# A change to a kernel

A Trainium2 kernel in raw Bass. Each change is traced through the code before it is run; then its result is given, and at the end why.

## The inputs

From the reference program:

~~~python
kernel_name = 'mk_seq_preln_d1_jaxref_r8_e2c8a8'
~~~

The reference program's inputs, by name, type and shape:

~~~text
L0_attn_x: float32 [8, 256, 128]
L0_attn_Wqkv: float32 [3072, 128]
L0_attn_bqkv: float32 [3072]
L0_attn_Wout: float32 [128, 1024]
L0_attn_bout: float32 [128]
L0_attn_rel_k_emb: float32 [129, 64]
L0_attn_rel_v_emb: float32 [129, 64]
L0_attn_alphas_raw: float32 [3, 16]
L0_ffn_base_w: float32 [128, 128]
L0_ffn_base_b: float32 [128]
L0_ffn_lora_A: float32 [128, 8]
L0_ffn_lora_B: float32 [8, 8, 128]
L0_ffn_router_w: float32 [8, 128]
L0_ffn_router_b: float32 [8]
~~~

## The kernel

This version passes the check below. Parts that the changes do not touch are left out, as marked.

~~~python
import numpy as np
import concourse.bass as bass
from concourse import mybir
from contextlib import ExitStack
def preln_attention_ffn(nc: bass.Bass, x_d, wqkv_d, bqkv_d, wout_d, bout_d, relk_d, relv_d, relvc_d, alphas_d,
                        wffn_d, bffn_d, lorab_d, out_d):
    f32, bf16 = mybir.dt.float32, mybir.dt.bfloat16
    ALU, ACT = mybir.AluOpType, mybir.ActivationFunctionType
    AX = mybir.AxisListType
    B, N, DIM = x_d.shape
    P = 128
    VOCAB, DH = relv_d.shape
    MAXREL = (VOCAB - 1) // 2
    NP = wqkv_d.shape[1] // (3 * P)
    ORDER = alphas_d.shape[1] // NP
    TOPK = 32
    ROUNDS = TOPK // 8
    SCALE = DH ** -0.5
    E_ = 8
    R_ = lorab_d.shape[0] // E_
    SCALING = 16 / R_
    EPS = 1e-5
    T = N // P
    TILES = B * T
    PAIRS = B * NP
    HEADS = 2 * PAIRS
    LOW = -3.0e38
    PENALTY = 1.0e30
    STEEP = 2.0 ** 64
    WIN = 192
    FILL = MAXREL - 1
    DYN = P + FILL
    ROW = 2 * DYN + P
    LEFT = MAXREL
    AROW = 2 * WIN + 2 * MAXREL
    FFN = DIM + E_ + R_
    DRING = 4
    band_d = [nc.dram_tensor(f"band_scratch{i}", (P, 2 * ROW), f32).ap() for i in range(2)]
    diag_d = [nc.dram_tensor(f"diag_scratch{i}", (P, AROW), f32).ap() for i in range(DRING)]
    ctx = ExitStack()
    with ctx:
        def sb(name, shape, dt=f32):
            return ctx.enter_context(nc.sbuf_tensor(name, shape, dt))
        def sem(name):
            return ctx.enter_context(nc.semaphore(name))
# ... lines 46 to 77 left out
        skew = [sb(f"skew{i}", [P, 2, T, WIN]) for i in range(2)]
        s_sb = [sb(f"s_sb{i}", [P, T, N]) for i in range(4)]
        top8 = [sb(f"top8_{i}", [P, T, TOPK]) for i in range(2)]
        work = [sb(f"work{t}", [P, 2, N]) for t in range(T)]
        pen = [sb(f"pen{i}", [P, T, N]) for i in range(2)]
        nmax = [sb(f"nmax{i}", [P, T]) for i in range(2)]
        limit = [sb(f"limit{i}", [P, T]) for i in range(2)]
        rsum = [sb(f"rsum{i}", [P, T]) for i in range(2)]
        rinv = [sb(f"rinv{i}", [P, T]) for i in range(2)]
        a_sb = [sb(f"a_sb{i}", [P, T, N]) for i in range(3)]
        aT = [sb(f"aT{i}", [P, 2, T, N]) for i in range(4)]
        clip = [sb(f"clip{i}", [P, 2, T, MAXREL]) for i in range(2)]
        diag = [sb(f"diag{i}", [P, 2, T, P]) for i in range(2)]
        diagT = [sb(f"diagT{i}", [P, 2, T, P]) for i in range(2)]
        r1T = [sb(f"r1T{i}", [P, N]) for i in range(3)]
# ... lines 93 to 105 left out
        def pb(name):
            return ctx.enter_context(nc.psum_tensor(name, [P, 512], f32))
# ... lines 108 to 116 left out
        relk_in, cols_in, w_in, w_in2, late_in, wout_in, ffn_in = (
            sem(n) for n in ("relk_in", "cols_in", "w_in", "w_in2", "late_in", "wout_in", "ffn_in"))
        made, scratch_zero = sem("made"), sem("scratch_zero")
        relk_done, cols_done, relv_done = sem("relk_done"), sem("cols_done"), sem("relv_done")
        alpha_exp, alpha_done, wk_done = sem("alpha_exp"), sem("alpha_done"), sem("wk_done")
# ... lines 122 to 124 left out
        p_ready, band_saved, band_filled = sem("p_ready"), sem("band_saved"), sem("band_filled")
        band_out = [sem(f"band_out{i}") for i in range(4)]
        skew_in = [sem(f"skew_in{i}") for i in range(4)]
        s_ready, s_saved, s_added = sem("s_ready"), sem("s_saved"), sem("s_added")
        top_step, nmax_done = sem("top_step"), sem("nmax_done")
        limit_done, ramp_done, pen_added = sem("limit_done"), sem("ramp_done"), sem("pen_added")
        exp_done, rinv_done, normed = sem("exp_done"), sem("rinv_done"), sem("normed")
        diag_out = [sem(f"diag_out{i}") for i in range(DRING)]
        diag_in = [sem(f"diag_in{i}") for i in range(DRING)]
        t_ready, t_saved = sem("t_ready"), sem("t_saved")
        g_ready, g_saved, clipped = sem("g_ready"), sem("g_saved"), sem("clipped")
        v_ready, v_saved = sem("v_ready"), sem("v_saved")
        r1_ready, r2_ready, r3_ready = sem("r1_ready"), sem("r2_ready"), sem("r3_ready")
# ... lines 138 to 148 left out
        def on(p):
            return 0 <= p < PAIRS
        def past(p):
            return min(p + 1, PAIRS)
        def reach(eng, semaphore, value):
            if value > 0:
                eng.wait_ge(semaphore, value)
        def ring(eng, semaphores, i):
            if i >= 0:
                eng.wait_ge(semaphores[i % len(semaphores)], 16 * (i // len(semaphores) + 1))
        SLOTS = range(-3, PAIRS + 4)
        MADE = 1 + 1 + 1 + 4 + 1 + 1 + 1
        DONE = TILES - T
        GROUPS = TILES // 4
        @block.sync
        def _(sp):
            for g in range(GROUPS):
                sp.dma_start(x_sb[:, 4 * g:4 * g + 4, :], x_d[2 * g:2 * g + 2].rearrange("b (t p) d -> p (b t) d", p=P)
                             ).then_inc(x_in[g], 16)
                if g == 0:
                    sp.dma_start(wqkv[:, 0:2, :], wqkv_d[:, 0:2 * 3 * P].rearrange("p (h c) -> p h c", h=2)).then_inc(w_in, 16)
            sp.dma_start(wqkv[:, 2:NP, :], wqkv_d[:, 2 * 3 * P:].rearrange("p (h c) -> p h c", h=NP - 2)).then_inc(w_in2, 16)
            sp.wait_ge(made, MADE)
            for i in range(2):
                dst = bass.AP(band_d[i].tensor, DYN, [[2 * ROW, P], [ROW, 2], [1, P]])
                sp.dma_start(dst, zeros[:, 0:2 * P].rearrange("p (h c) -> p h c", h=2)).then_inc(scratch_zero, 16)
            for dst, src in ((relvc[0:DH, :], relvc_d), (relvc[DH:P, :], relvc_d),
                             (relv[:, 0, :], relv_d[0:P, :]), (relv[:, 1, :], relv_d[1:VOCAB, :]),
# ... lines 177 to 179 left out
                             (al[DH:P], alphas_d[1:2, :].rearrange("o (h c) -> o h c", h=NP).to_broadcast([DH, NP, ORDER]))):
                sp.dma_start(dst, src).then_inc(late_in, 16)
            sp.wait_ge(scratch_zero, 16 * 2)
            def load_wout():
                for dst, src in ((wout[:], wout_d.rearrange("(h p) n -> p h n", p=P)), (bout[:], bout_d.to_broadcast([P, DIM]))):
                    sp.dma_start(dst, src).then_inc(wout_in, 16)
                for i in range(DRING):
                    dst = bass.AP(diag_d[i].tensor, 0, [[AROW, P], [LEFT + 2 * WIN, 2], [1, LEFT]])
                    sp.dma_start(dst, zeros[:, 0:2 * LEFT].rearrange("p (h c) -> p h c", h=2)).then_inc(scratch_zero, 16)
            def load_ffn():
                for dst, src in ((wffn[:], wffn_d), (bffn[:, 0:DIM + E_], bffn_d.to_broadcast([P, DIM + E_])),
                                 (lorab[0:E_ * R_, :], lorab_d), (lorab[E_ * R_:P, :], lorab_d)):
                    sp.dma_start(dst, src).then_inc(ffn_in, 16)
            def send_a(g):
                sp.wait_ge(normed, T * (g + 1))
                if g < DRING:
                    sp.wait_ge(scratch_zero, 16 * (2 + DRING))
                ring(sp, diag_in, g - DRING)
                src = bass.AP(a_sb[g % 3][:].tensor, 0, [[T * N, P], [N + MAXREL, T], [1, WIN]])
                dst = bass.AP(diag_d[g % DRING].tensor, LEFT, [[AROW, P], [WIN, T], [1, WIN]])
                sp.dma_start(dst, src).then_inc(diag_out[g % DRING], 16)
            def fetch_diagonals(g):
                p = g // 2
                ring(sp, diag_out, g)
                reach(sp, g_ready, p - 1)
                src = bass.AP(diag_d[g % DRING].tensor, 0, [[AROW + 1, P], [LEFT + WIN + 1, T], [1, P]])
                sp.dma_start(diag[p % 2][:, g % 2, :, :], src).then_inc(diag_in[g % DRING], 16)
            def slot(q):
                if on(q + 1):
                    p = q + 1
                    reach(sp, s_added, 2 * (p - 1))
                    for h in range(2):
                        ring(sp, band_out, 2 * p + h)
                        src = bass.AP(band_d[p % 2].tensor, h * ROW + P - 1, [[2 * ROW - 1, P], [DYN, T], [1, WIN]])
                        sp.dma_start(skew[p % 2][:, h, :, :], src).then_inc(skew_in[(2 * p + h) % 4], 16)
                if on(q - 1):
                    send_a(2 * q - 2)
                    fetch_diagonals(2 * q - 2)
                if on(q + 2):
                    p = q + 2
                    for h in range(2):
                        sp.wait_ge(band_filled, p + 1)
                        ring(sp, skew_in, 2 * p + h - 4)
                        dst = bass.AP(band_d[p % 2].tensor, h * ROW, [[2 * ROW, P], [DYN + P, T], [1, DYN]])
                        sp.dma_start(dst, band[p % 2][:, h, :].rearrange("p (t c) -> p t c", t=T)
                                     ).then_inc(band_out[(2 * p + h) % 4], 16)
                if on(q - 1):
                    send_a(2 * q - 1)
                    fetch_diagonals(2 * q - 1)
            for q in SLOTS:
                slot(q)
                if q == -1:
                    load_wout()
                if q == 2:
                    load_ffn()
            for i, (a, e) in enumerate(((0, 4), (4, B - 1), (B - 1, B))):
                sp.wait_ge(o_done, T * (i + 1))
                sp.dma_start(out_d[a:e].rearrange("b (t p) d -> p (b t) d", p=P), o_sb[:, T * a:T * e, :]).then_inc(out_sent, 16)
            sp.wait_ge(out_sent, 48)
        @block.gpsimd
        def _(pool):
            nc.gpsimd.memset(ones[:], 1.0).then_inc(made, 1)
            nc.gpsimd.memset(zeros[:], 0.0).then_inc(made, 1)
            pool.wait_ge(made, 2)
            nc.gpsimd.affine_select(out=ident[:], in_=ones[:], compare_op=ALU.is_equal, fill=0.0, base=0,
                                    pattern=[[-1, P]], channel_multiplier=1).then_inc(made, 1)
            for h in range(2):
                nc.gpsimd.affine_select(out=mask[:, h, 0, :], in_=ones[:, 0:MAXREL], compare_op=ALU.is_ge, fill=0.0,
                                        base=-1, pattern=[[1, MAXREL]], channel_multiplier=-1).then_inc(made, 1)
                nc.gpsimd.affine_select(out=mask[:, h, 1, :], in_=ones[:, 0:MAXREL], compare_op=ALU.is_ge, fill=0.0,
                                        base=-1 - MAXREL, pattern=[[-1, MAXREL]], channel_multiplier=1).then_inc(made, 1)
            pool.wait_ge(made, 7)
            nc.gpsimd.tensor_scalar(mask[:, :, 1, :], mask[:, :, 1, :], -1.0, 1.0, ALU.mult, ALU.mult).then_inc(made, 1)
            nc.gpsimd.memset(bffn[:, DIM + E_:FFN], 0.0).then_inc(made, 1)
            nc.gpsimd.memset(warm[:], 1.0).then_inc(made, 1)
            def add_skew(g):
                p = g // 2
                ring(pool, skew_in, g)
                pool.wait_ge(s_saved, g + 1)
                near = bass.AP(s_sb[g % 4][:].tensor, 0, [[T * N, P], [N + MAXREL, T], [1, WIN]])
                nc.gpsimd.tensor_tensor(near, near, skew[p % 2][:, g % 2, :, :], ALU.add).then_inc(s_added, 1)
            def negative_max(g):
                pool.wait_ge(top_step, 14 * g + 2)
                reach(pool, exp_done, T * (g - 1))
                nc.gpsimd.tensor_scalar(nmax[g % 2][:], top8[g % 2][:, :, 0], -1.0, 1.0, ALU.mult,
                                        ALU.mult).then_inc(nmax_done, 1)
            def scale_limit(g):
                pool.wait_ge(top_step, 14 * (g + 1))
                reach(pool, ramp_done, T * (g - 1))
                nc.gpsimd.tensor_scalar(limit[g % 2][:], top8[g % 2][:, :, TOPK - 1], STEEP, 1.0, ALU.mult,
                                        ALU.mult).then_inc(limit_done, 1)
            def fill_band(p):
                pool.wait_ge(band_saved, 2 * (p + 1))
                edges = bass.AP(band[p % 2][:].tensor, FILL, [[2 * T * DYN, P], [T * DYN, 2], [2 * P - 1, 2], [0, FILL]])
                beyond = bass.AP(band[p % 2][:].tensor, 0, [[2 * T * DYN, P], [T * DYN, 2], [FILL + 2 * P, 2], [1, FILL]])
                nc.gpsimd.tensor_scalar(beyond, edges, 1.0, 1.0, ALU.mult, ALU.mult).then_inc(band_filled, 1)
            def add_penalty(g):
                pool.wait_ge(ramp_done, T * (g + 1))
                nc.gpsimd.tensor_tensor(s_sb[g % 4][:], s_sb[g % 4][:], pen[g % 2][:], ALU.subtract).then_inc(pen_added, 1)
            def normalise(g):
                pool.wait_ge(rinv_done, g + 1)
                for t in range(T):
                    nc.gpsimd.tensor_scalar(a_sb[g % 3][:, t, :], a_sb[g % 3][:, t, :], rinv[g % 2][:, t:t + 1], 1.0,
                                            ALU.mult, ALU.mult).then_inc(normed, 1)
            def clip_block(p):
                pool.wait_ge(t_saved, 2 * p + 2)
                reach(pool, r1_ready, 2 * (p - 1))
                src = bass.AP(aT[p % 4][:].tensor, MAXREL, [[2 * T * N, P], [T * N, 2], [N + MAXREL, T], [1, MAXREL]])
                nc.gpsimd.tensor_tensor(clip[p % 2][:], src, mask[:], ALU.mult).then_inc(clipped, 1)
            def scale_wout(hp, a, e):
                pool.wait_ge(alpha_done, 1)
                pool.wait_ge(wout_in, 16 * 2)
                for i in range(a, e):
                    nc.gpsimd.tensor_scalar(wk[:, i, hp, :], wout[:, hp, :], al[:, hp, i:i + 1], 1.0, ALU.mult,
                                            ALU.mult).then_inc(wk_done, 1)
            def slot(q):
                if on(q - 1):
                    scale_limit(2 * q - 1)
                if on(q - 2):
                    clip_block(q - 2)
                if on(q):
                    negative_max(2 * q)
                if on(q - 1):
                    add_penalty(2 * q - 1)
                if on(q + 2):
                    fill_band(q + 2)
                if on(q):
                    add_skew(2 * q + 1)
                if on(q - 1):
                    normalise(2 * q - 1)
                if on(q):
                    scale_limit(2 * q)
                    negative_max(2 * q + 1)
                if 1 <= q <= NP:
                    scale_wout(q - 1, 0, 2)
                if on(q):
                    add_penalty(2 * q)
                if on(q + 1):
                    add_skew(2 * q + 2)
                if 1 <= q <= NP:
                    scale_wout(q - 1, 2, ORDER)
                if on(q):
                    normalise(2 * q)
            def add_base(i, a, e):
                pool.wait_ge(f_saved, e // T)
                if i == 2:
                    pool.wait_ge(z_done, 1)
                pool.wait_ge(y_done, e // T)
                nc.gpsimd.tensor_tensor(y_sb[:, a:e, :], y_sb[:, a:e, :], ffn[:, a:e, 0:DIM], ALU.add).then_inc(by_done, 1)
            for q in range(-3, PAIRS - 1):
                slot(q)
            q = PAIRS - 1
            scale_limit(2 * q - 1)
            clip_block(q - 2)
            negative_max(2 * q)
            add_penalty(2 * q - 1)
            add_skew(2 * q + 1)
            normalise(2 * q - 1)
            scale_limit(2 * q)
            negative_max(2 * q + 1)
            add_penalty(2 * q)
            normalise(2 * q)
            clip_block(q - 1)
            clip_block(q)
            for i, (a, e) in enumerate(((0, 4), (4, 8), (8, DONE), (DONE, TILES))):
                add_base(i, a, e)
        @block.scalar
        def _(act):
            for dst, src, semaphore in ((relk[0:DH, :], relk_d, relk_in), (relk[DH:P, :], relk_d, relk_in),
                                        (bqkv[:], bqkv_d.rearrange("p (h c) -> p h c", h=NP), cols_in)):
                act.dma_start(dst, src).then_inc(semaphore, 16)
            act.wait_ge(var_done, 1)
            nc.scalar.activation(std[:, 0:4], mv[:, 0:4, 1], ACT.Sqrt).then_inc(std_done, 1)
            def save_xnT(g):
                act.wait_ge(xnT_ready, g + 1)
                nc.scalar.copy(xnT[:, g * 4 * P:(g + 1) * 4 * P], ps_y[:]).then_inc(xnT_saved, 1)
            def save_aT(g):
                p = g // 2
                act.wait_ge(t_ready, g + 1)
                reach(act, r3_ready, 2 * (p - 3))
                nc.scalar.copy(aT[p % 4][:, g % 2, :, :].rearrange("p c n -> p (c n)"), ps_a[:]).then_inc(t_saved, 1)
            def ramp(g):
                act.wait_ge(limit_done, g + 1)
                reach(act, pen_added, g - 1)
                for t in range(T):
                    nc.scalar.activation(pen[g % 2][:, t, :], s_sb[g % 4][:, t, :], ACT.Relu, bias=limit[g % 2][:, t:t + 1],
                                         scale=-STEEP).then_inc(ramp_done, 1)
            def exponent(g):
                act.wait_ge(pen_added, g + 1)
                act.wait_ge(nmax_done, g + 1)
                reach(act, t_ready, g - 2)
                ring(act, diag_out, g - 3)
                reach(act, rinv_done, g - 1)
                for t in range(T):
                    nc.scalar.activation(a_sb[g % 3][:, t, :], s_sb[g % 4][:, t, :], ACT.Exp, bias=nmax[g % 2][:, t:t + 1],
                                         scale=1.0, accum_out=rsum[g % 2][:, t:t + 1]).then_inc(exp_done, 1)
            def save_queries(p):
                hp = p % NP
                if p == 0:
                    act.wait_ge(q0_ready, 1)
                else:
                    act.wait_ge(qk_ready, p + 1)
                reach(act, s_ready, 2 * (p - 2))
                nc.scalar.activation(q_sb[p % 3][:], ps_qk[:, 0:N], ACT.Identity, bias=bqkv[:, hp, 0:1],
                                     scale=1.0).then_inc(qk_saved, 1)
                if p == 0:
                    act.wait_ge(qk_ready, 1)
                ps_k = ps_a[:, 0:N] if p == 0 else ps_qk[:, N:2 * N]
                nc.scalar.activation(k_sb[p % 3][:], ps_k, ACT.Identity, bias=kcol[:, hp:hp + 1],
                                     scale=SCALE).then_inc(qk_saved, 1)
            def save_band(p):
                for h in range(2):
                    ring(act, band_out, 2 * p + h - 4)
                    act.wait_ge(p_ready, 2 * p + h + 1)
                    nc.scalar.copy(band[p % 2][:, h, FILL:FILL + 2 * P], ps_p[h][:, 0:2 * P]).then_inc(band_saved, 1)
            def save_scores(p):
                for h in range(2):
                    act.wait_ge(s_ready, 2 * p + h + 1)
                    reach(act, exp_done, T * (2 * p + h - 3))
                    nc.scalar.copy(s_sb[(2 * p + h) % 4][:].rearrange("p t n -> p (t n)"), ps_s[h][:]).then_inc(s_saved, 1)
            def save_diagonals(p):
                act.wait_ge(g_ready, p + 1)
                reach(act, r1_ready, 2 * (p - 1))
                nc.scalar.copy(diagT[p % 2][:].rearrange("p h t n -> p (h t n)"), ps_d[:]).then_inc(g_saved, 1)
            def save_values(p):
                act.wait_ge(v_ready, p + 1)
                reach(act, r1_ready, 2 * (p - 1))
                nc.scalar.copy(v_sb[p % 2][:].rearrange("p t d -> p (t d)"), ps_v[:, 0:N]).then_inc(v_saved, 1)
            def save_first(p):
                hp = p % NP
                act.wait_ge(r1_ready, 2 * p + 2)
                reach(act, proj_done, p - 2)
                for t in range(T):
                    nc.scalar.activation(r1T[p % 3][:, t * P:(t + 1) * P], ps_r1[:, t * P:(t + 1) * P], ACT.Identity,
                                         bias=rcol[:, hp, t:t + 1], scale=1.0).then_inc(r1_saved, 1)
            def save_second(p):
                act.wait_ge(r2_ready, 2 * p + 2)
                reach(act, proj_done, p - 1)
                nc.scalar.copy(r2T[p % 2][:], ps_r2[:, 0:N]).then_inc(r2_saved, 1)
            def save_third(p):
                act.wait_ge(r3_ready, 2 * p + 2)
                reach(act, proj_done, p - 1)
                nc.scalar.copy(r3T[p % 2][:], ps_r3[:, 0:N]).then_inc(r3_saved, 1)
            def save_rows(q):
                i = q - 2
                a, e = (0 if on(q - 2) else 1), (2 if on(q - 3) else 1)
                act.wait_ge(rows_ready, i + 1)
                reach(act, r2_ready, 2 * (i - 1))
                reach(act, r3_ready, 2 * (i - 2))
                nc.scalar.copy(rows[i % 2][:, a:e, :, :].rearrange("p r t d -> p (r t d)"),
                               ps_rows[:, a * N:e * N]).then_inc(rows_saved, 1)
            def slot(q):
                if on(q - 1):
                    ramp(2 * q - 1)
                if on(q + 3):
                    save_queries(q + 3)
                if on(q + 2):
                    save_band(q + 2)
                if on(q - 1):
                    exponent(2 * q - 1)
                    save_aT(2 * q - 2)
                if on(q - 2):
                    save_diagonals(q - 2)
                if on(q + 1):
                    save_scores(q + 1)
                if on(q):
                    ramp(2 * q)
                if on(q - 3):
                    save_second(q - 3)
                if on(q - 4):
                    save_third(q - 4)
                if on(q - 2):
                    save_first(q - 2)
                if on(q):
                    exponent(2 * q)
                if on(q - 1):
                    save_aT(2 * q - 1)
                    save_values(q - 1)
                if on(q - 2):
                    save_rows(q)
            def root(a, e):
                nc.scalar.activation(std[:, a:e], mv[:, a:e, 1], ACT.Sqrt).then_inc(std2_done, 1)
            def save_ynT(g, a, e):
                act.wait_ge(ynT_ready, g + 1)
                nc.scalar.copy(ynT[:, a * P:e * P], ps_x[g][:, 0:(e - a) * P]).then_inc(ynT_saved, 1)
            def gate_weights(i, a, e):
                act.wait_ge(lmax_done, i + 1)
                nc.scalar.activation(gate[:, a:e, :], gate[:, a:e, :], ACT.Exp).then_inc(gate_exp, 1)
            def save_zT(i, a, e):
                act.wait_ge(zT_ready, i + 1)
                nc.scalar.mul(zT[:, a:e, :].rearrange("p b n -> p (b n)"), ps_z[i][:, 0:(e - a) * P],
                              SCALING).then_inc(zT_saved, 1)
# ... lines 472 to 481 left out
            act.wait_ge(late_in, 16 * 8)
            nc.scalar.activation(al[:], al[:], ACT.Exp, scale=-1.0).then_inc(alpha_exp, 1)
            act.wait_ge(relv_done, 2 * T + 1)
            for q in range(0, PAIRS):
# ... lines 486 to 526 left out
        def _(dve):
            steps = [0]
            def own(ins):
                steps[0] += 1
                ins.then_inc(dve_p, 1)
                dve.wait_ge(dve_p, steps[0])
            def moments(a, e):
# ... lines 534 to 540 left out
                dve.wait_ge(row_stats, 2 * e)
                nc.vector.tensor_scalar(mv[:, a:e, 1], mv[:, a:e, 1], EPS, None, ALU.add).then_inc(var_done, 1)
            def normal_rows(a, e):
                own(nc.vector.reciprocal(rstd[:, a:e], std[:, a:e]))
                for i in range(a, e):
                    nc.vector.tensor_scalar(xn[:, i, :], x_sb[:, i, :], mv[:, i, 0:1], rstd[:, i:i + 1],
                                            ALU.subtract, ALU.mult).then_inc(xn_done, 1)
            moments(0, 4)
            dve.wait_ge(std_done, 1)
            normal_rows(0, 4)
            dve.wait_ge(relk_in, 32)
            own(nc.vector.tensor_scalar(relkt[:, 0, :], relk[:, 0:P], relk[:, P:VOCAB], None, ALU.subtract))
            nc.vector.tensor_scalar(relkt[:, 1, :], relk[:, 1:VOCAB], relk[:, 0:1], None, ALU.subtract).then_inc(relk_done, 1)
            dve.wait_ge(cols_in, 16)
            nc.vector.tensor_scalar(kcol[:], bqkv[:, :, 1], SCALE, None, ALU.mult).then_inc(cols_done, 1)
            moments(4, TILES)
            dve.wait_ge(std_done, 2)
            normal_rows(4, TILES)
            dve.wait_ge(late_in, 16 * 8)
            for t in range(T):
                nc.vector.tensor_scalar(rcol[:, :, t], bqkv[:, :, 2], relvc[:, t:t + 1], None, ALU.add).then_inc(relv_done, 1)
                nc.vector.tensor_tensor(relv[:, t, :], relv[:, t, :], edge[:, t, :], ALU.subtract).then_inc(relv_done, 1)
            nc.vector.tensor_tensor(clipv[:], edge[:, 1, :], edge[:, 0, :], ALU.subtract).then_inc(relv_done, 1)
            STEPS = T * (2 * ROUNDS - 1)
            def divide(g):
                dve.wait_ge(exp_done, T * (g + 1))
                reach(dve, normed, T * (g - 1))
                nc.vector.reciprocal(rinv[g % 2][:], rsum[g % 2][:]).then_inc(rinv_done, 1)
            def top(g):
                m, s = top8[g % 2], s_sb[g % 4]
                step = STEPS * g
                dve.wait_ge(s_added, g + 1)
                reach(dve, nmax_done, g - 1)
                reach(dve, limit_done, g - 1)
                for n in range(ROUNDS):
                    for t in range(T):
                        src = s[:, t, :] if n == 0 else work[t][:, (n - 1) % 2, :]
                        if n:
                            dve.wait_ge(top_step, step - T + 1)
                        nc.vector.max(m[:, t, 8 * n:8 * n + 8], src).then_inc(top_step, 1)
                        step += 1
                    if n < ROUNDS - 1:
                        for t in range(T):
                            src = s[:, t, :] if n == 0 else work[t][:, (n - 1) % 2, :]
                            dve.wait_ge(top_step, step - T + 1)
                            nc.vector.match_replace(work[t][:, n % 2, :], m[:, t, 8 * n:8 * n + 8], src,
                                                    LOW).then_inc(top_step, 1)
                            step += 1
                    if n == 2 and g > 0:
                        divide(g - 1)
            def add_projection(b):
                i = slice(T * b, T * (b + 1))
                dve.wait_ge(proj_done, NP * (b + 1))
                nc.vector.tensor_tensor(y_sb[:, i, :], ps_y[:, 0:T * DIM].rearrange("p (t c) -> p t c", t=T), y_sb[:, i, :],
                                        ALU.add).then_inc(y_done, 1)
            def row_moments(b):
                n = 2 * TILES + 2 * T * b
                dve.wait_ge(y_done, b + 1)
                for t in range(T):
                    nc.vector.bn_stats(stats[:, T * b + t, :], y_sb[:, T * b + t, :]).then_inc(row_stats, 1)
                for t in range(T):
                    dve.wait_ge(row_stats, n + t + 1)
                    nc.vector.bn_aggr(mv[:, T * b + t, :], stats[:, T * b + t, :]).then_inc(row_stats, 1)
            def mask_last(g):
                dve.wait_ge(top_step, STEPS * (g + 1))
                dve.wait_ge(pen_added, g - 1)
                for t in range(T):
                    own(nc.vector.tensor_scalar(pen[g % 2][:, t, :], s_sb[g % 4][:, t, :], top8[g % 2][:, t, TOPK - 1:TOPK],
                                                PENALTY, ALU.is_lt, ALU.mult))
                nc.vector.tensor_tensor(s_sb[g % 4][:], s_sb[g % 4][:], pen[g % 2][:], ALU.subtract).then_inc(pen_added, 1)
            def normalise_last(g):
                dve.wait_ge(rinv_done, g + 1)
                for t in range(T):
                    nc.vector.tensor_scalar(a_sb[g % 3][:, t, :], a_sb[g % 3][:, t, :], rinv[g % 2][:, t:t + 1], None,
                                            ALU.mult).then_inc(normed, 1)
            def second_normal(a, e):
                for i in range(a, e):
                    nc.vector.tensor_scalar(yn[:, i, :], y_sb[:, i, :], mv[:, i, 0:1], rstd[:, i:i + 1],
                                            ALU.subtract, ALU.mult).then_inc(yn_done, 1)
            def ready_variance(a, e):
                dve.wait_ge(row_stats, 2 * TILES + 2 * e)
                nc.vector.tensor_scalar(mv[:, a:e, 1], mv[:, a:e, 1], EPS, None, ALU.add).then_inc(y_stats, 1)
            def add_layer_bias(b):
                dve.wait_ge(f_ready, b + 1)
                nc.vector.tensor_tensor(ffn[:, T * b:T * (b + 1), :],
                                        ps_f[b][:, 0:T * FFN].rearrange("p (t c) -> p t c", t=T),
                                        bffn[:].unsqueeze(1).to_broadcast([P, T, FFN]), ALU.add).then_inc(f_saved, 1)
            def low_rank(i, a, e):
# ... lines 629 to 631 left out
                nc.vector.tensor_tensor(gate[:, a:e, :], ffn[:, a:e, DIM:DIM + E_],
                                        lmax[:, a:e].unsqueeze(2).to_broadcast([P, n, E_]), ALU.subtract).then_inc(lmax_done, 1)
                dve.wait_ge(gate_exp, i + 1)
                own(nc.vector.tensor_reduce(gsum[:, a:e], gate[:, a:e, :], AX.X, ALU.add))
# ... lines 636 to 638 left out
                nc.vector.tensor_tensor(z_sb[:, a:e, :, :], gbf[:, a:e, :].unsqueeze(3).to_broadcast([P, n, E_, R_]),
                                        ffn[:, a:e, DIM + E_:FFN].unsqueeze(2).to_broadcast([P, n, E_, R_]),
                                        ALU.mult).then_inc(z_done, 1)
            def send_rows(i, a, e):
                dve.wait_ge(by_done, (2, 3, 4)[i])
                for t in range(T):
                    dve.wait_ge(l_ready, T * i + t + 1)
                    nc.vector.tensor_tensor(o_sb[:, T * a + t:T * e:T, :],
                                            ps_l[T * i + t][:, 0:(e - a) * DIM].rearrange("p (i d) -> p i d", d=DIM),
                                            y_sb[:, T * a + t:T * e:T, :], ALU.add).then_inc(o_done, 1)
            for g in range(HEADS):
                top(g)
                if g == 0:
                    dve.wait_ge(alpha_exp, 1)
                    own(nc.vector.tensor_scalar(al[:], al[:], 1.0, None, ALU.add))
                    nc.vector.reciprocal(al[:], al[:]).then_inc(alpha_done, 1)
                q = g // 2
                if g == 2 * (PAIRS - 3):
                    ready_variance(0, DONE)
                if g % 2 == 0 and q >= NP + 4 and q % NP == 4:
                    add_projection(q // NP - 1)
                    row_moments(q // NP - 1)
            mask_last(HEADS - 1)
            dve.wait_ge(std2_done, 1)
            own(nc.vector.reciprocal(rstd[:, 0:DONE], std[:, 0:DONE]))
            second_normal(0, 4)
            divide(HEADS - 1)
            normalise_last(HEADS - 1)
            second_normal(4, DONE)
            dve.wait_ge(ffn_in, 64)
            for b in range(B - 1):
                add_layer_bias(b)
            low_rank(0, 0, DONE)
            add_projection(B - 1)
            row_moments(B - 1)
            dve.wait_ge(row_stats, 4 * TILES)
            nc.vector.tensor_scalar(mv[:, DONE:TILES, 1], mv[:, DONE:TILES, 1], EPS, None, ALU.add).then_inc(y_stats, 1)
            send_rows(0, 0, 4)
            dve.wait_ge(std2_done, 2)
# ... lines 678 to 684 left out
        def _(pe):
            mm, transpose = nc.tensor.matmul, nc.tensor.transpose
            def normal_columns(g):
                pe.wait_ge(xn_done, 4 * (g + 1))
                reach(pe, xnT_saved, g)
                for i in range(4):
                    last = transpose(ps_y[:, i * P:(i + 1) * P], xn[:, 4 * g + i, :], ident[:])
                last.then_inc(xnT_ready, 1)
            def attention_columns(g):
                pe.wait_ge(normed, T * (g + 1))
                reach(pe, t_saved, g)
                for c in range(T):
                    for t in range(T):
                        last = transpose(ps_a[:, c * N + t * P:c * N + (t + 1) * P],
                                         a_sb[g % 3][:, t, c * P:(c + 1) * P], ident[:])
                last.then_inc(t_ready, 1)
            def queries_and_keys(p):
                b, hp = divmod(p, NP)
                pe.wait_ge(xnT_saved, b // 2 + 1)
                if p == 0:
# ... lines 705 to 715 left out
            def values(p):
                b, hp = divmod(p, NP)
                pe.wait_ge(qk_saved, 2 * past(p + 4))
                reach(pe, v_saved, p)
                for c in range(T):
                    last = mm(ps_v[:, c * P:(c + 1) * P], xnT[:, b * N + c * P:b * N + (c + 1) * P],
                              wqkv[:, hp, 2 * P:3 * P], start=True, stop=True)
                last.then_inc(v_ready, 1)
            def relative_keys(p):
                pe.wait_ge(relk_done, 1)
                pe.wait_ge(qk_saved, 2 * p + 1)
                reach(pe, band_saved, 2 * p)
                reach(pe, r3_saved, p - 6)
                reach(pe, r2_saved, p - 5)
                for t in range(T):
                    for h in range(2):
                        d = slice(h * DH, (h + 1) * DH)
                        last = mm(ps_p[h][:, t * P:(t + 1) * P], q_sb[p % 3][d, t * P:(t + 1) * P], relkt[d, t, :],
                                  start=True, stop=True)
                        if t == T - 1:
                            last.then_inc(p_ready, 1)
            def scores(p):
                pe.wait_ge(qk_saved, 2 * p + 2)
                reach(pe, s_saved, 2 * p)
                for t in range(T):
                    for h in range(2):
                        d = slice(h * DH, (h + 1) * DH)
                        last = mm(ps_s[h][:, t * N:(t + 1) * N], q_sb[p % 3][d, t * P:(t + 1) * P], k_sb[p % 3][d, :],
                                  start=True, stop=True)
                        if t == T - 1:
                            last.then_inc(s_ready, 1)
            def diagonal_columns(p):
                for g in (2 * p, 2 * p + 1):
                    ring(pe, diag_in, g)
                reach(pe, rows_saved, p)
                for h in range(2):
                    for t in range(T):
                        last = transpose(ps_d[:, (h * T + t) * P:(h * T + t + 1) * P], diag[p % 2][:, h, t, :], ident[:])
                last.then_inc(g_ready, 1)
            def first_power(p):
                pe.wait_ge(v_saved, p + 1)
                pe.wait_ge(t_saved, 2 * p + 2)
                pe.wait_ge(g_saved, p + 1)
                pe.wait_ge(clipped, p + 1)
                for c in range(T):
                    for h in range(2):
                        d = slice(h * DH, (h + 1) * DH)
                        mm(ps_r1[d, 0:N], v_sb[p % 2][:, c, d], aT[p % 4][:, h, c, :], start=(c == 0), stop=False)
                for t in range(T):
                    for h in range(2):
                        d = slice(h * DH, (h + 1) * DH)
                        mm(ps_r1[d, t * P:(t + 1) * P], relv[:, t, :], diagT[p % 2][:, h, t, :], start=False, stop=False)
                for h in range(2):
                    d = slice(h * DH, (h + 1) * DH)
                    mm(ps_r1[d, MAXREL:MAXREL + P], clipv[:], clip[p % 2][:, h, :, :].rearrange("p t n -> p (t n)"),
                       start=False, stop=True).then_inc(r1_ready, 1)
            def next_power(ps, r, i, p, ready):
                for c in range(T):
                    for h in range(2):
                        d = slice(h * DH, (h + 1) * DH)
                        last = mm(ps[d, 0:N], r[:, i, c, d], aT[p % 4][:, h, c, :], start=(c == 0), stop=(c == T - 1))
                        if c == T - 1:
                            last.then_inc(ready, 1)
            def project(p):
                b, hp = divmod(p, NP)
                pe.wait_ge(wk_done, ORDER * min(p + 1, NP))
                pe.wait_ge(r1_saved, 2 * p + 2)
                pe.wait_ge(r2_saved, p + 1)
# ... lines 784 to 794 left out
            def second_power(p):
                pe.wait_ge(rows_saved, p + 1)
                pe.wait_ge(band_saved, 2 * past(p + 5))
                reach(pe, r2_saved, p)
                next_power(ps_r2, rows[p % 2], 0, p, r2_ready)
            def third_power(p):
                pe.wait_ge(rows_saved, p + 2)
                pe.wait_ge(band_saved, 2 * past(p + 6))
                reach(pe, r3_saved, p)
                next_power(ps_r3, rows[(p + 1) % 2], 1, p, r3_ready)
# ... lines 805 to 813 left out
            def slot(q):
                if on(q + 3):
                    queries_and_keys(q + 3)
                if on(q + 2):
                    relative_keys(q + 2)
                if on(q + 1):
                    scores(q + 1)
                if on(q - 1):
                    attention_columns(2 * q - 2)
                if on(q - 2):
                    diagonal_columns(q - 2)
                if on(q - 3):
                    second_power(q - 3)
                if on(q - 4):
                    third_power(q - 4)
                if on(q - 2):
                    first_power(q - 2)
                if on(q - 1):
                    attention_columns(2 * q - 1)
                    values(q - 1)
                if on(q - 4):
                    project(q - 4)
                if on(q - 2):
                    powers_back(q)
            def second_columns(g, a, e):
                pe.wait_ge(yn_done, e)
                reach(pe, ynT_saved, g - 1)
                for i in range(a, e):
                    last = transpose(ps_x[g][:, (i - a) * P:(i - a + 1) * P], yn[:, i, :], ident[:])
                last.then_inc(ynT_ready, 1)
            def layer(b):
                pe.wait_ge(ynT_saved, 4 if b < B - 1 else 5)
                reach(pe, f_saved, b - 1)
                for t in range(T):
                    i = b * T + t
                    last = mm(ps_f[b][:, t * FFN:(t + 1) * FFN], ynT[:, i * P:(i + 1) * P], wffn[:], start=True, stop=True)
                last.then_inc(f_ready, 1)
            def middle_columns(i, a, e):
                pe.wait_ge(z_done, 1 if e < B else 2)
                for b in range(a, e):
                    last = transpose(ps_z[i][:, (b - a) * P:(b - a + 1) * P],
                                     z_sb[:, T * b:T * (b + 1), :, :].rearrange("p t e r -> p (t e r)"), ident[:])
                last.then_inc(zT_ready, 1)
            def experts(i, a, e):
                pe.wait_ge(zT_saved, i + 1)
                for b in range(a, e):
                    for t in range(T):
                        z = slice(t * E_ * R_, (t + 1) * E_ * R_)
                        last = mm(ps_l[T * i + t][:, (b - a) * DIM:(b - a + 1) * DIM], zT[z, b, :], lorab[z, :],
                                  start=True, stop=True)
                        if b == e - 1:
                            last.then_inc(l_ready, 1)
            pe.wait_ge(made, MADE)
            normal_columns(0)
            queries_and_keys(0)
# ... lines 869 to 920 left out
def kernel(L0_attn_x, L0_attn_Wqkv, L0_attn_bqkv, L0_attn_Wout, L0_attn_bout, L0_attn_rel_k_emb,
# ... lines 922 to 949 left out
    for name, a in ins.items():
        a = np.ascontiguousarray(a)
        arrays[f"in_{name}"] = a
        args.append(nc.dram_tensor(f"in_{name}", a.shape, mybir.dt.from_np(a.dtype), kind="ExternalInput").ap())
    args.append(nc.dram_tensor("out_0", f["x"].shape, mybir.dt.float32, kind="ExternalOutput").ap())
# ... lines 955 to 958 left out
~~~

## The check

Each version is built for the chip and then run in the instruction-level simulator with its race detector on. The run must end, and the outputs must be finite and agree with the reference within bounds. A version can fail by a data race, a semaphore race, a deadlock, NaN or inf, wrong values, a read of memory that it has not written, or a refusal by the build. The simulator fills memory that was never written with NaN and refuses most reads of bytes that still belong to an earlier tile.

## Change 1, to the kernel above

~~~diff
--- before.py
+++ after.py
@@ -82,8 +82,9 @@
         pen = [sb(f"pen{i}", [P, T, N]) for i in range(2)]
         nmax = [sb(f"nmax{i}", [P, T]) for i in range(2)]
         limit = [sb(f"limit{i}", [P, T]) for i in range(2)]
-        rsum = [sb(f"rsum{i}", [P, T]) for i in range(2)]
-        rinv = [sb(f"rinv{i}", [P, T]) for i in range(2)]
+        rsum = [sb(f"rsum{i}", [P, 2, T]) for i in range(2)]
+        rinv = [sb(f"rinv{i}", [P, 2, T]) for i in range(2)]
+        minus = sb("minus", [P, 2, T])
         a_sb = [sb(f"a_sb{i}", [P, T, N]) for i in range(3)]
         aT = [sb(f"aT{i}", [P, 2, T, N]) for i in range(4)]
         clip = [sb(f"clip{i}", [P, 2, T, MAXREL]) for i in range(2)]
@@ -128,6 +129,7 @@
         s_ready, s_saved, s_added = sem("s_ready"), sem("s_saved"), sem("s_added")
         top_step, nmax_done = sem("top_step"), sem("nmax_done")
         limit_done, ramp_done, pen_added = sem("limit_done"), sem("ramp_done"), sem("pen_added")
+        last_masked, last_rinv, last_normed = sem("last_masked"), sem("last_rinv"), sem("last_normed")
         exp_done, rinv_done, normed = sem("exp_done"), sem("rinv_done"), sem("normed")
         diag_out = [sem(f"diag_out{i}") for i in range(DRING)]
         diag_in = [sem(f"diag_in{i}") for i in range(DRING)]
@@ -157,7 +159,7 @@
             if i >= 0:
                 eng.wait_ge(semaphores[i % len(semaphores)], 16 * (i // len(semaphores) + 1))
         SLOTS = range(-3, PAIRS + 4)
-        MADE = 1 + 1 + 1 + 4 + 1 + 1 + 1
+        MADE = 1 + 1 + 1 + 4 + 1 + 1 + 1 + 1
         DONE = TILES - T
         GROUPS = TILES // 4
         @block.sync
@@ -191,7 +193,10 @@
                                  (lorab[0:E_ * R_, :], lorab_d), (lorab[E_ * R_:P, :], lorab_d)):
                     sp.dma_start(dst, src).then_inc(ffn_in, 16)
             def send_a(g):
-                sp.wait_ge(normed, T * (g + 1))
+                if g < HEADS - 1:
+                    sp.wait_ge(normed, T * (g + 1))
+                else:
+                    sp.wait_ge(last_normed, T)
                 if g < DRING:
                     sp.wait_ge(scratch_zero, 16 * (2 + DRING))
                 ring(sp, diag_in, g - DRING)
@@ -212,9 +217,6 @@
                         ring(sp, band_out, 2 * p + h)
                         src = bass.AP(band_d[p % 2].tensor, h * ROW + P - 1, [[2 * ROW - 1, P], [DYN, T], [1, WIN]])
                         sp.dma_start(skew[p % 2][:, h, :, :], src).then_inc(skew_in[(2 * p + h) % 4], 16)
-                if on(q - 1):
-                    send_a(2 * q - 2)
-                    fetch_diagonals(2 * q - 2)
                 if on(q + 2):
                     p = q + 2
                     for h in range(2):
@@ -224,8 +226,10 @@
                         sp.dma_start(dst, band[p % 2][:, h, :].rearrange("p (t c) -> p t c", t=T)
                                      ).then_inc(band_out[(2 * p + h) % 4], 16)
                 if on(q - 1):
-                    send_a(2 * q - 1)
-                    fetch_diagonals(2 * q - 1)
+                    for g in (2 * q - 2, 2 * q - 1):
+                        send_a(g)
+                    for g in (2 * q - 2, 2 * q - 1):
+                        fetch_diagonals(g)
             for q in SLOTS:
                 slot(q)
                 if q == -1:
@@ -252,6 +256,8 @@
             nc.gpsimd.tensor_scalar(mask[:, :, 1, :], mask[:, :, 1, :], -1.0, 1.0, ALU.mult, ALU.mult).then_inc(made, 1)
             nc.gpsimd.memset(bffn[:, DIM + E_:FFN], 0.0).then_inc(made, 1)
             nc.gpsimd.memset(warm[:], 1.0).then_inc(made, 1)
+            nc.gpsimd.memset(minus[:], -1.0).then_inc(made, 1)
+            pool.wait_ge(made, MADE)
             def add_skew(g):
                 p = g // 2
                 ring(pool, skew_in, g)
@@ -276,20 +282,26 @@
             def add_penalty(g):
                 pool.wait_ge(ramp_done, T * (g + 1))
                 nc.gpsimd.tensor_tensor(s_sb[g % 4][:], s_sb[g % 4][:], pen[g % 2][:], ALU.subtract).then_inc(pen_added, 1)
+            def reciprocals(p, h):
+                pool.wait_ge(exp_done, T * (2 * p + h))
+                reach(pool, normed, T * 2 * (p - 1))
+                nc.gpsimd.tensor_tensor(rinv[p % 2][:, 0:h, :], rsum[p % 2][:, 0:h, :], minus[:, 0:h, :],
+                                        ALU.pow).then_inc(rinv_done, 1)
             def normalise(g):
-                pool.wait_ge(rinv_done, g + 1)
-                for t in range(T):
-                    nc.gpsimd.tensor_scalar(a_sb[g % 3][:, t, :], a_sb[g % 3][:, t, :], rinv[g % 2][:, t:t + 1], 1.0,
+                p = g // 2
+                pool.wait_ge(rinv_done, p + 1)
+                for t in range(T):
+                    nc.gpsimd.tensor_scalar(a_sb[g % 3][:, t, :], a_sb[g % 3][:, t, :], rinv[p % 2][:, g % 2, t:t + 1], 1.0,
                                             ALU.mult, ALU.mult).then_inc(normed, 1)
             def clip_block(p):
                 pool.wait_ge(t_saved, 2 * p + 2)
                 reach(pool, r1_ready, 2 * (p - 1))
                 src = bass.AP(aT[p % 4][:].tensor, MAXREL, [[2 * T * N, P], [T * N, 2], [N + MAXREL, T], [1, MAXREL]])
                 nc.gpsimd.tensor_tensor(clip[p % 2][:], src, mask[:], ALU.mult).then_inc(clipped, 1)
-            def scale_wout(hp, a, e):
+            def scale_wout(hp):
                 pool.wait_ge(alpha_done, 1)
                 pool.wait_ge(wout_in, 16 * 2)
-                for i in range(a, e):
+                for i in range(ORDER):
                     nc.gpsimd.tensor_scalar(wk[:, i, hp, :], wout[:, hp, :], al[:, hp, i:i + 1], 1.0, ALU.mult,
                                             ALU.mult).then_inc(wk_done, 1)
             def slot(q):
@@ -306,20 +318,19 @@
                 if on(q):
                     add_skew(2 * q + 1)
                 if on(q - 1):
-                    normalise(2 * q - 1)
+                    reciprocals(q - 1, 2)
                 if on(q):
                     scale_limit(2 * q)
                     negative_max(2 * q + 1)
-                if 1 <= q <= NP:
-                    scale_wout(q - 1, 0, 2)
+                if on(q - 1):
+                    normalise(2 * q - 2)
+                    normalise(2 * q - 1)
                 if on(q):
                     add_penalty(2 * q)
                 if on(q + 1):
                     add_skew(2 * q + 2)
                 if 1 <= q <= NP:
-                    scale_wout(q - 1, 2, ORDER)
-                if on(q):
-                    normalise(2 * q)
+                    scale_wout(q - 1)
             def add_base(i, a, e):
                 pool.wait_ge(f_saved, e // T)
                 if i == 2:
@@ -334,10 +345,13 @@
             negative_max(2 * q)
             add_penalty(2 * q - 1)
             add_skew(2 * q + 1)
-            normalise(2 * q - 1)
+            reciprocals(q - 1, 2)
             scale_limit(2 * q)
             negative_max(2 * q + 1)
+            normalise(2 * q - 2)
+            normalise(2 * q - 1)
             add_penalty(2 * q)
+            reciprocals(q, 1)
             normalise(2 * q)
             clip_block(q - 1)
             clip_block(q)
@@ -365,14 +379,17 @@
                     nc.scalar.activation(pen[g % 2][:, t, :], s_sb[g % 4][:, t, :], ACT.Relu, bias=limit[g % 2][:, t:t + 1],
                                          scale=-STEEP).then_inc(ramp_done, 1)
             def exponent(g):
-                act.wait_ge(pen_added, g + 1)
+                if g < HEADS - 1:
+                    act.wait_ge(pen_added, g + 1)
+                else:
+                    act.wait_ge(last_masked, 1)
                 act.wait_ge(nmax_done, g + 1)
                 reach(act, t_ready, g - 2)
                 ring(act, diag_out, g - 3)
-                reach(act, rinv_done, g - 1)
+                reach(act, rinv_done, g // 2 - 1)
                 for t in range(T):
                     nc.scalar.activation(a_sb[g % 3][:, t, :], s_sb[g % 4][:, t, :], ACT.Exp, bias=nmax[g % 2][:, t:t + 1],
-                                         scale=1.0, accum_out=rsum[g % 2][:, t:t + 1]).then_inc(exp_done, 1)
+                                         scale=1.0, accum_out=rsum[g // 2 % 2][:, g % 2, t:t + 1]).then_inc(exp_done, 1)
             def save_queries(p):
                 hp = p % NP
                 if p == 0:
@@ -437,7 +454,6 @@
                     save_band(q + 2)
                 if on(q - 1):
                     exponent(2 * q - 1)
-                    save_aT(2 * q - 2)
                 if on(q - 2):
                     save_diagonals(q - 2)
                 if on(q + 1):
@@ -448,6 +464,8 @@
                     save_second(q - 3)
                 if on(q - 4):
                     save_third(q - 4)
+                if on(q - 1):
+                    save_aT(2 * q - 2)
                 if on(q - 2):
                     save_first(q - 2)
                 if on(q):
@@ -562,10 +580,9 @@
                 nc.vector.tensor_tensor(relv[:, t, :], relv[:, t, :], edge[:, t, :], ALU.subtract).then_inc(relv_done, 1)
             nc.vector.tensor_tensor(clipv[:], edge[:, 1, :], edge[:, 0, :], ALU.subtract).then_inc(relv_done, 1)
             STEPS = T * (2 * ROUNDS - 1)
-            def divide(g):
+            def divide_last(g):
                 dve.wait_ge(exp_done, T * (g + 1))
-                reach(dve, normed, T * (g - 1))
-                nc.vector.reciprocal(rinv[g % 2][:], rsum[g % 2][:]).then_inc(rinv_done, 1)
+                nc.vector.reciprocal(rinv[g // 2 % 2][:, g % 2, :], rsum[g // 2 % 2][:, g % 2, :]).then_inc(last_rinv, 1)
             def top(g):
                 m, s = top8[g % 2], s_sb[g % 4]
                 step = STEPS * g
@@ -586,8 +603,6 @@
                             nc.vector.match_replace(work[t][:, n % 2, :], m[:, t, 8 * n:8 * n + 8], src,
                                                     LOW).then_inc(top_step, 1)
                             step += 1
-                    if n == 2 and g > 0:
-                        divide(g - 1)
             def add_projection(b):
                 i = slice(T * b, T * (b + 1))
                 dve.wait_ge(proj_done, NP * (b + 1))
@@ -607,12 +622,13 @@
                 for t in range(T):
                     own(nc.vector.tensor_scalar(pen[g % 2][:, t, :], s_sb[g % 4][:, t, :], top8[g % 2][:, t, TOPK - 1:TOPK],
                                                 PENALTY, ALU.is_lt, ALU.mult))
-                nc.vector.tensor_tensor(s_sb[g % 4][:], s_sb[g % 4][:], pen[g % 2][:], ALU.subtract).then_inc(pen_added, 1)
+                nc.vector.tensor_tensor(s_sb[g % 4][:], s_sb[g % 4][:], pen[g % 2][:], ALU.subtract).then_inc(last_masked, 1)
             def normalise_last(g):
-                dve.wait_ge(rinv_done, g + 1)
-                for t in range(T):
-                    nc.vector.tensor_scalar(a_sb[g % 3][:, t, :], a_sb[g % 3][:, t, :], rinv[g % 2][:, t:t + 1], None,
-                                            ALU.mult).then_inc(normed, 1)
+                dve.wait_ge(last_rinv, 1)
+                for t in range(T):
+                    nc.vector.tensor_scalar(a_sb[g % 3][:, t, :], a_sb[g % 3][:, t, :],
+                                            rinv[g // 2 % 2][:, g % 2, t:t + 1], None,
+                                            ALU.mult).then_inc(last_normed, 1)
             def second_normal(a, e):
                 for i in range(a, e):
                     nc.vector.tensor_scalar(yn[:, i, :], y_sb[:, i, :], mv[:, i, 0:1], rstd[:, i:i + 1],
@@ -662,7 +678,7 @@
             dve.wait_ge(std2_done, 1)
             own(nc.vector.reciprocal(rstd[:, 0:DONE], std[:, 0:DONE]))
             second_normal(0, 4)
-            divide(HEADS - 1)
+            divide_last(HEADS - 1)
             normalise_last(HEADS - 1)
             second_normal(4, DONE)
             dve.wait_ge(ffn_in, 64)
@@ -691,7 +707,10 @@
                     last = transpose(ps_y[:, i * P:(i + 1) * P], xn[:, 4 * g + i, :], ident[:])
                 last.then_inc(xnT_ready, 1)
             def attention_columns(g):
-                pe.wait_ge(normed, T * (g + 1))
+                if g < HEADS - 1:
+                    pe.wait_ge(normed, T * (g + 1))
+                else:
+                    pe.wait_ge(last_normed, T)
                 reach(pe, t_saved, g)
                 for c in range(T):
                     for t in range(T):
@@ -818,14 +837,14 @@
                     relative_keys(q + 2)
                 if on(q + 1):
                     scores(q + 1)
-                if on(q - 1):
-                    attention_columns(2 * q - 2)
                 if on(q - 2):
                     diagonal_columns(q - 2)
                 if on(q - 3):
                     second_power(q - 3)
                 if on(q - 4):
                     third_power(q - 4)
+                if on(q - 1):
+                    attention_columns(2 * q - 2)
                 if on(q - 2):
                     first_power(q - 2)
                 if on(q - 1):
~~~

### Trace

1. Hunks in order.
 - `rsum`, `rinv` become `[P, 2, T]` by pair parity; `minus` `[P, 2, T]` is new.
 - New semaphores `last_masked`, `last_rinv`, `last_normed`; `MADE` goes from 10 to 11.
 - SP: `send_a` of the last head waits on `last_normed`; both sends, then both fetches, now follow the band stores.
 - Pool: memset of `minus`, a wait on `made`; `reciprocals(p, h)` with `ALU.pow`; `normalise` indexes `rinv[p % 2][:, g % 2, ...]`; both heads of a pair are normalised together; `scale_wout` is undivided; the tail is rewritten.
 - ACT: last `exponent` waits on `last_masked`; `rinv_done` threshold is `g // 2 - 1`; the even `save_aT` moves after `save_third`.
 - DVE: `divide` leaves `top`; `divide_last`, `mask_last` and `normalise_last` use the new semaphores.
 - PE: last `attention_columns` waits on `last_normed`; the even one moves after `third_power`.

2. Does `made` reach 11? Increments: ones, zeros, ident, four mask selects, the mask scaling, bffn, warm, minus. That is 1+1+1+4+1+1+1+1 = 11. All are Pool's and precede `pool.wait_ge(made, MADE)`, so `minus` is complete before the first pow. `pool.wait_ge(made, 7)` comes before later increments are issued and keeps its meaning.

3. Is the new pow operand set legal? Output, `rsum` and `minus` are f32 SBUF slices of shape `[P, h, T]`, all over 128 partitions, with no PSUM. The partition is dim 0. `rsum` is a sum of exponentials with the row maximum subtracted, so positive, and rsum^-1 is finite. The Trainium skill does not say whether GpSimd's `tensor_tensor` takes pow. No printed rule refuses it, but the absence of a rule proves nothing; some build risk remains.

4. Do the pow reads meet complete sums? For p=0, h=2 the wait is `exp_done >= T*2 = 4`: heads 0 and 1. For p=5 it is 24: heads 0 to 11. For the tail's `reciprocals(PAIRS-1, 1)` it is T*(HEADS-1), exactly through head HEADS-2, and only row 0 is read. The increments all come from ACT in order. The last head's row 1 is read by `divide_last` after `exp_done >= T*HEADS`.

5. Can `exponent` overwrite `rsum` early? Heads 4 and 5 (p=2) reuse `rsum[0]`, last read by `reciprocals(0, 2)`. The wait is `rinv_done >= 1`, which that instruction gives. Last pair: `rinv_done >= PAIRS-2`, the completion of `reciprocals(PAIRS-3, 2)`. The threshold matches one increment per pair.

6. Can `rinv` be overwritten early? `reciprocals(p)` waits `normed >= T*2*(p-1)`; p=2 needs 4, heads 0 and 1, the previous readers of `rinv[0]`. For the last pair, DVE writes row 1 without waiting on `normed`. Its old reader is Pool's `normalise(HEADS-5)`. With g=HEADS-1, `exponent(g)` waits `t_ready >= g-2`, thus `attention_columns(g-3)`, which waited `normed >= T*(g-2)` and covers head g-4 = HEADS-5. DVE then waits on `exp_done`. The chain is complete. Pool's row 0 and DVE's row 1 are different bytes.

7. Same-engine read-after-write: `normalise(g)` waits `rinv_done >= p+1`, met by `reciprocals(p)`, including the tail's one-row form. `normalise_last` waits on `last_rinv`, so DVE does not rely on queue order either.

8. Is `a_sb` safe, three buffers with normalisation later? `exponent(g)` replaces head g-3 and waits `t_ready >= g-2` and `diag_out` of g-3. These cover PE and the DMA; both follow `normed`, so Pool is covered. For g=6: head 3 transposed, `diag_out[3] >= 16`.

9. Does grouping the heads close a cycle? Take slot 5. Pool: `add_penalty(9)`, `fill_band(7)`, `add_skew(11)`, `reciprocals(4, 2)` (needs exponent 9), `scale_limit(10)`, `negative_max(11)`, `normalise(8)`, `normalise(9)`, `add_penalty(10)`, `add_skew(12)`.
 ACT runs `exponent(9)` early; it needs `t_ready >= 7`, head 6, normalised in Pool slot 4, and `diag_out` of 6, sent in SP slot 4. `negative_max(11)` needs the first round of `top(11)`, whose input is `add_skew(11)` and whose waits are `nmax_done >= 10` and `limit_done >= 10`: head 9's, already made. `negative_max(11)` also needs exponent 9 only. `ramp(10)` needs `scale_limit(10)`, which precedes normalisation. `exponent(10)` needs `t_ready >= 8`, head 7 of the previous slot. No backward edge appears.

10. ACT against PE in that slot. PE: diagonals 3, second power 2, third power 1, then attention 8, first power 3, attention 9. ACT: save diagonals 3, scores 6, ramp 10, second 2, third 1, save aT 8, first 3, exponent 10, save aT 9. The orders agree. `second_power(2)` needs `rows_saved >= 3`, given by `save_rows(4)`, and `band_saved >= 16`, the bands of pair 7 saved before exponent 9. `third_power(1)` has the same rows threshold and past pair 7. `diagonal_columns(3)` needs fetches 6 and 7, SP slot 4. `save_aT(8)` needs `r3_ready >= 2`, third power 0. Attention 8 needs `t_saved >= 8`, head 7 saved last slot. `clip_block(3)` at Pool's start needs `t_saved >= 8` too, reached once ACT slot 4 ends.

11. SP in slot 5: skew fetch for pair 6 waits `s_added >= 10`, done in Pool slot 4; band store for pair 7 waits `band_filled >= 8`, before Pool's normalisation. Sends 8 and 9 wait on `normed` 18 and 20. Pool's `add_skew(12)` needs the skew already issued before those sends. Moving sends behind the stores therefore creates no circle. The send of 9 no longer follows fetch 8, but `ring(sp, diag_in, g - DRING)` still guards each scratch: fetches 4 and 5. Fetches 8 and 9 wait on their own `diag_out`, and `g_ready >= 3` protects `diag[0]` from pair 2's readers.

12. Could those semaphore rings mix increments? Send g+4 waits on `diag_in` of g. Fetch g+4 waits for `g_ready` past pair g//2, hence PE's wait is over. ACT's wait for `diag_out` of g-3 would share with send g+1, which depends on exponent g+1, later on ACT. No mixing.

13. Did removing `divide` from DVE drop an order that later code used? `top` writes `top8` and `work`; readers of `top8` are covered by `nmax_done` and `limit_done`, and `work` is DVE's own. `s_sb` reuse runs through limit, ramp, penalty, exponent on ACT. `add_projection` at q waits for projections through q-5, PE slot q-1, which needs nothing from `top(2q+1)`. DVE also no longer has to satisfy `rinv_done`; Pool does.

14. The last heads. Pool tail: q=PAIRS-1, penalty 2q-1, reciprocals(q-1), normalise 2q-2 and 2q-1, penalty 2q, reciprocals(q,1), normalise 2q. `normed` ends at T*(HEADS-1). Only `g < HEADS-1` waits need it. `mask_last` waits `pen_added >= HEADS-2`, covering the former reader of `pen[1]`, HEADS-3, then increments `last_masked`; `exponent(HEADS-1)` waits for it. Its `t_ready >= HEADS-3` is met through `normalise(2q-2)`, which does not await the last exponent. SP's final pair sends HEADS-2, then HEADS-1 after `last_normed >= T`; head HEADS-1's computation does not need fetch HEADS-2. Splitting the two producers by semaphore removes ambiguity rather than adding it.

15. `scale_wout(q-1)` still issues ORDER increments per block in slots 1 to NP; `project(0)` asks for ORDER at slot 4. The tails of ACT and PE, the aliases of PSUM names, and any further use of these semaphores are in left-out lines; nothing is assumed of them. Space grows by at most tens of bytes a partition, though `sb` padding is unseen.

16. Weighing: no printed wait lacks its producer, and every reuse closes. The riskiest access is DVE's write to `rinv[g // 2 % 2][:, g % 2, :]` without a `normed` wait, closed by `reach(act, t_ready, g - 2)` followed by `exp_done`. Residual risk is pow on Pool at build and the hidden tails. The forecast is a pass.

Verdict before the run: it passes the check (chance of passing: 78 in 100).

### Result

The version passed the check. It also gave the right result on a Trainium2 chip.

## Why change 1 passed

A near version failed with a semaphore race:

~~~text
SemaphoreRace: Activation (I-7902) waits for semaphore $147 pen_added >= 127, which can be met by Pool (I-3880) (incremented it to 127) and also by DVE (I-11879) (incremented it to 128): on hardware the wait may pass after either.
~~~

From that version to this one (the hunks that bear on the fault; 3 others are left out):

~~~diff
--- before.py
+++ after.py
@@ -130,4 +130,5 @@
         top_step, nmax_done = sem("top_step"), sem("nmax_done")
         limit_done, ramp_done, pen_added = sem("limit_done"), sem("ramp_done"), sem("pen_added")
+        last_masked, last_rinv, last_normed = sem("last_masked"), sem("last_rinv"), sem("last_normed")
         exp_done, rinv_done, normed = sem("exp_done"), sem("rinv_done"), sem("normed")
         diag_out = [sem(f"diag_out{i}") for i in range(DRING)]
@@ -376,5 +380,8 @@
                                          scale=-STEEP).then_inc(ramp_done, 1)
             def exponent(g):
-                act.wait_ge(pen_added, g + 1)
+                if g < HEADS - 1:
+                    act.wait_ge(pen_added, g + 1)
+                else:
+                    act.wait_ge(last_masked, 1)
                 act.wait_ge(nmax_done, g + 1)
                 reach(act, t_ready, g - 2)
@@ -616,11 +623,11 @@
                     own(nc.vector.tensor_scalar(pen[g % 2][:, t, :], s_sb[g % 4][:, t, :], top8[g % 2][:, t, TOPK - 1:TOPK],
                                                 PENALTY, ALU.is_lt, ALU.mult))
-                nc.vector.tensor_tensor(s_sb[g % 4][:], s_sb[g % 4][:], pen[g % 2][:], ALU.subtract).then_inc(pen_added, 1)
+                nc.vector.tensor_tensor(s_sb[g % 4][:], s_sb[g % 4][:], pen[g % 2][:], ALU.subtract).then_inc(last_masked, 1)
             def normalise_last(g):
-                dve.wait_ge(rinv_done, PAIRS + 1)
+                dve.wait_ge(last_rinv, 1)
                 for t in range(T):
                     nc.vector.tensor_scalar(a_sb[g % 3][:, t, :], a_sb[g % 3][:, t, :],
                                             rinv[g // 2 % 2][:, g % 2, t:t + 1], None,
-                                            ALU.mult).then_inc(normed, 1)
+                                            ALU.mult).then_inc(last_normed, 1)
             def second_normal(a, e):
                 for i in range(a, e):
~~~

The easiest place to break is the hand-over of the last head from Pool to DVE. The message's 127 and 128 give HEADS = 128.

In the kernel before the change, `top(127)` ran `divide(126)`, whose `dve.wait_ge(exp_done, T * (g + 1))` held DVE until `exponent(126)` had finished. That exponent had waited for `pen_added >= 127`. DVE's increment in `mask_last(127)` therefore came after Pool's 127th.

The change removes `divide(g - 1)` from `top`. The only wait on `pen_added` left before the increment is `dve.wait_ge(pen_added, g - 1)`, that is 126; the waits in `top(127)` on `s_added`, `nmax_done` and `limit_done` are met by Pool instructions issued before `add_penalty(126)`. Pool's `add_penalty(126)` and DVE's `mask_last(127)` are then unordered.

The near version still had DVE increment `pen_added`, so ACT's wait for 127, by its value `exponent(126)`, could be met by DVE alone. ACT could then read `s_sb` of head 126 before its penalty was subtracted (not run).

Here `mask_last` ends in `.then_inc(last_masked, 1)`, and only the last exponent waits with `act.wait_ge(last_masked, 1)`. `pen_added` stays Pool's alone and ends at 127.

The rule comes from the message: a wait must not be one that can be met by one engine's increment and also by another engine's instead, when nothing orders the two.

The trace in hindsight. The forecast was right. Step 14 decided it: "Splitting the two producers by semaphore removes ambiguity" names the right mechanism, but does not derive which ambiguity. Step 13 asked what order the removal of `divide` dropped and followed the buffers, `add_projection` and `rinv_done`, but not `pen_added`. It missed that `divide(126)` had ordered DVE's `pen_added` increment after Pool's. That is an omission; the new semaphore makes the lost order unnecessary.

The slot 5 thresholds in steps 9 to 11, the 11 increments of `made` in step 2 and the HEADS-5 chain in step 6 hold.

The result settles step 3's doubt whether Pool accepts `ALU.pow` in `tensor_tensor`, and step 15's doubts about the left-out lines and space.

To carry over. When a wait is removed from an engine that also increments a semaphore shared with another engine, recount at every threshold whether an increment that the wait does not count is still ordered after the wait or after the increments it counts, above all where the last item changes engine.
